# A change to a kernel

A Trainium2 kernel in raw Bass. Each change is traced through the code before it is run; then its result is given, and at the end why.

## The inputs

From the reference program:

~~~python
kernel_name = 'mk_lm_tower_d1_tok_ids1024_r4_bd6b4f'
~~~

The reference program's inputs, by name, type and shape:

~~~text
x: int32 [64, 128]
L0_tok_tw0: float32 [64, 256]
L0_tok_tw1: float32 [448, 256]
L0_tok_tw2: float32 [3584, 256]
L0_tok_tw3: float32 [46161, 256]
L0_tok_ts0: float32 [1, 256]
L0_tok_ts1: float32 [1, 256]
L0_tok_ts2: float32 [1, 256]
L0_tok_ts3: float32 [1, 256]
L0_attn_norm1_w: float32 [256]
L0_attn_in_proj_w: float32 [1064, 256]
L0_attn_conv_w: float32 [544, 1, 4]
L0_attn_conv_b: float32 [544]
L0_attn_A_param: float32 [8, 16]
L0_attn_dt_bias: float32 [8]
L0_attn_D_skip: float32 [8]
L0_attn_out_proj_w: float32 [256, 512]
L0_attn_out_proj_b: float32 [256]
L0_attn_norm2_w: float32 [256]
L0_attn_fc1_w: float32 [1024, 256]
L0_attn_fc1_b: float32 [1024]
L0_attn_fc2_w: float32 [256, 1024]
L0_attn_fc2_b: float32 [256]
L0_ffn_weight_int8: int8 [256, 256]
L0_ffn_weight_scale: float32 [256, 1]
L0_ffn_bias: float32 [256]
~~~

## The kernel

This version passes the check below. Parts that the changes do not touch are left out, as marked.

~~~python
from contextlib import ExitStack
import concourse.bass as bass
from concourse import mybir
from concourse.alu_op_type import AluOpType as ALU
ACT = mybir.ActivationFunctionType
AX = mybir.AxisListType
F32 = mybir.dt.float32
BF16 = mybir.dt.bfloat16
I32 = mybir.dt.int32
I8 = mybir.dt.int8
P = 128
SEQS, LEN, D = 64, 128, 256
# ... lines 13 to 23 left out
CH = 2
CL = LEN // CH
# ... lines 26 to 45 left out
        self.sem, self.per = sem, per
    def at(self, g, k=None):
        return g * self.per + (self.per if k is None else k)
def build(nc, a, out):
    with ExitStack() as ctx:
# ... lines 51 to 66 left out
        causal = sb("causal", [P, CH, CL])
# ... lines 68 to 103 left out
        with ExitStack() as part:
# ... lines 105 to 135 left out
            def _(sp):
# ... lines 137 to 141 left out
                for n, (src, np_, nr, _) in enumerate(tiles):
# ... lines 143 to 194 left out
            def _(dve):
# ... lines 196 to 230 left out
                for n, (_, np_, nr, tier) in enumerate(tiles):
# ... lines 232 to 297 left out
        X2 = sb("X2", [P, CL, 2, LANES])
        Gs = sb("Gs", [P, CL + 1, 2, LANES])
        stp = sb("stp", [P, 2, LANES])
        rm = sb("rm", [P, CL, LANES])
# ... lines 302 to 304 left out
        bk = sb("bk", [P, CL, LANES])
# ... lines 306 to 309 left out
        qbd = [sb(f"qbd{i}", [P, CH, 4, CL]) for i in range(2)]
        MT = [sb(f"MT{i}", [P, CH, 4, CL]) for i in range(2)]
        uT = sb("uT", [P, UT, TOK])
        utok = sb("utok", [P, G, DIN])
        sz = sb("sz", [P, UT, TOK])
        gl = [sb(f"gl{i}", [P, TOK]) for i in range(LEAD)]
        ssq = sb("ssq", [P, 6, G])
        half = sb("half", [P, G])
        eps5 = sb("eps5", [P, G])
        eps6 = sb("eps6", [P, G])
        st3 = sb("st3", [P, G, 6])
        mv3 = sb("mv3", [P, G, 2])
        mx3 = sb("mx3", [P, G])
        scan_rows = nc.dram_tensor("scan_rows", (SMALL, TOK), F32, kind="Internal").ap()
        begun = sem("begun")
        quant = signal("quant", 5 * G)
        bn = signal("bn", G)
        ln = signal("ln", 6)
        xr_ready = signal("xr_ready", G)
        xr_T = signal("xr_T", KD)
        xT_ready = signal("xT_ready", KD)
        small_mm = signal("small_mm", 1)
        tap0 = signal("tap0", 1)
        dt_in = signal("dt_in", 2)
        cv = signal("cv", TAPS - 1)
        bc_silu = signal("bc_silu", 1)
        bc_sq = signal("bc_sq", 1)
        dt_act = signal("dt_act", 2)
        ss_mm = signal("ss_mm", 1)
        nrm_act = signal("nrm_act", 2)
        nrm_dve = signal("nrm_dve", 3)
        d_ready = signal("d_ready", 1)
        bc_ready = signal("bc_ready", 1)
        d_stored = signal("d_stored", 16)
        bc_stored = signal("bc_stored", 16)
        d_in = signal("d_in", 16 * 4 * HG)
        b_in = signal("b_in", 16 * 2 * 4)
        c_in = signal("c_in", 16 * 2 * 4)
        x_ready = signal("x_ready", 4)
        bk_ready = signal("bk_ready", HG)
        rec = signal("rec", 2 * CL)
        sq_ready = signal("sq_ready", 1)
        kq = signal("kq", 11)
        inverted = signal("inverted", 1)
        k_ready = signal("k_ready", 3)
        q_ready = signal("q_ready", HG)
        u_mm = signal("u_mm", UT)
        u_tap0 = signal("u_tap0", UT)
        u_cv = signal("u_cv", UT * (TAPS - 1))
        u_ready = signal("u_ready", UT)
        z_mm = signal("z_mm", UT)
        z_ready = signal("z_ready", UT)
        u_T = signal("u_T", G)
        utok_ready = signal("utok_ready", G)
        stats_held = signal("stats_held", 2)
        xl_dve = signal("xl_dve", G)
        xl_ready = signal("xl_ready", 1)
        qbd_ready = signal("qbd_ready", 4 * HG * G)
        s_mm = signal("s_mm", HG * G)
        m_ready = signal("m_ready", HG * G)
        y_mm = signal("y_mm", HG * G)
        gate1 = signal("gate1", UT)
        yg_ready = signal("yg_ready", UT)
        o_mm = signal("o_mm", 2)
        x2_ready = signal("x2_ready", 2)
        ssq_ready = signal("ssq_ready", G)
        rsq = signal("rsq", 12)
        xm_ready = signal("xm_ready", G)
        xm_T = signal("xm_T", KD)
        xmT_ready = signal("xmT_ready", KD)
        f1_mm = signal("f1_mm", FT)
        gelu = signal("gelu", FT)
        f2_mm = signal("f2_mm", FT + 1)
        hx = signal("hx", 2)
        h2_ready = signal("h2_ready", 2)
        stats3 = signal("stats3", G)
        bn3 = signal("bn3", G)
        mu3_ready = signal("mu3_ready", 1)
        ln3 = signal("ln3", 2)
        x3 = signal("x3", G)
        mx = signal("mx", 2)
        def since(g, n=1):
# ... lines 392 to 401 stand in the diff
                lambda j: dve.tensor_scalar(v(j), v(j), tk(2, j), tk(3, j), ALU.min, ALU.max),
# ... lines 403 to 413 stand in the diff
                dve.bn_stats(st[:, j, :], rows(g, j))
            dve.drain()
            for j in range(G):
                dve.bn_aggr(mv[:, j, :], st[:, j, :]).then_inc(bn.sem, 1)
        def pool_norm_factors(pool, g):
            pool.wait_ge(bn.sem, bn.at(g))
            var = mv[:, :, 1]
            if since(g):
                pool.wait_ge(stats_held.sem, stats_held.at(g - 1))
                pool.wait_ge(xr_ready.sem, xr_ready.at(g - 1))
            pool.tensor_tensor(lnst[:, 0, :], var, eps5[:], ALU.add).then_inc(ln.sem, 1)
            pool.wait_ge(ln.sem, ln.at(g, 1))
            pool.tensor_tensor(lnst[:, 1, :], lnst[:, 0, :], half[:, 0:G], ALU.pow).then_inc(ln.sem, 1)
            pool.wait_ge(ln.sem, ln.at(g, 2))
            pool.tensor_tensor(lnst[:, 2, :], lnst[:, 1, :], lnst[:, 1, :], ALU.mult).then_inc(ln.sem, 1)
            pool.wait_ge(ln.sem, ln.at(g, 3))
            pool.tensor_tensor(lnst[:, 3, :], lnst[:, 2, :], var, ALU.mult).then_inc(ln.sem, 1)
            pool.wait_ge(ln.sem, ln.at(g, 4))
            pool.tensor_tensor(lnst[:, 3, :], lnst[:, 3, :], eps6[:], ALU.add).then_inc(ln.sem, 1)
            pool.wait_ge(ln.sem, ln.at(g, 5))
            pool.tensor_tensor(lnst[:, 4, :], lnst[:, 3, :], half[:, 0:G], ALU.pow).then_inc(ln.sem, 1)
        def dve_rms_rows(dve, g):
            if since(g):
                dve.wait_ge(xr_T.sem, xr_T.at(g - 1))
            if since(g, 3):
                dve.wait_ge(xm_T.sem, xm_T.at(g - 3))
            dve.wait_ge(ln.sem, ln.at(g))
            for j in range(G):
                dve.tensor_scalar(xr[:, j, :], rows(g, j), mv[:, j, 0:1], lnst[:, 1, j:j + 1],
                                  ALU.subtract, ALU.mult).then_inc(x3r.sem, 1)
            for j in range(G):
                dve.wait_ge(x3r.sem, x3r.at(g, j + 1))
                dve.tensor_scalar(xr[:, j, :], xr[:, j, :], lnst[:, 4, j:j + 1], None, ALU.mult) \
                    .then_inc(xr_ready.sem, 1)
        x3r = signal("xr_ln", G)
        def pe_transpose_rows(pe, g):
            pe.wait_ge(xr_ready.sem, xr_ready.at(g))
            if since(g, 2):
                pe.wait_ge(utok_ready.sem, utok_ready.at(g - 2))
            elif since(g):
                pe.wait_ge(bc_ready.sem, bc_ready.at(0))
                pe.wait_ge(d_ready.sem, d_ready.at(0))
            for k in range(KD):
                for j in range(G):
                    last = pe.transpose(tb[k][:, j * LEN:(j + 1) * LEN], xr[:, j, k * P:(k + 1) * P], ident[:])
                last.then_inc(xr_T.sem, 1)
        def act_rows_T(act, g):
            if since(g):
                act.wait_ge(z_mm.sem, z_mm.at(g - 1))
            for k in range(KD):
                act.wait_ge(xr_T.sem, xr_T.at(g, k + 1))
                act.activation(xT[:, k, :], tb[k][:, :], ACT.Copy).then_inc(xT_ready.sem, 1)
        def project(pe, dst, c0, c1, done):
            for k in range(KD):
                last = pe.matmul(dst, w_in[:, k, c0:c1], xT[:, k, :], start=(k == 0), stop=(k == KD - 1))
            last.then_inc(done, 1)
        def pe_small(pe, g):
            pe.wait_ge(xT_ready.sem, xT_ready.at(g))
            project(pe, tb[0][0:SMALL, :], 2 * DIN, 2 * DIN + SMALL, small_mm.sem)
        BC = slice(0, 2 * NST)
        DT = slice(2 * NST, SMALL)
        def act_small_in(act, g):
            ps = tb[0]
            act.wait_ge(small_mm.sem, small_mm.at(g))
            act.activation(bc[BC, :], ps[BC, :], ACT.Identity, bias=c("bc_bias", 0, BC), scale=c("bc_tap", TAPS - 1, BC)) \
                .then_inc(tap0.sem, 1)
            act.activation(bc[DT, :], ps[DT, :], ACT.Identity, bias=c("dt_bias", 0, DT)).then_inc(dt_in.sem, 1)
            act.activation(bsq[DT, :], ps[DT, :], ACT.Abs, bias=c("dt_bias", 0, DT)).then_inc(dt_in.sem, 1)
        def act_small_silu(act, g):
            act.wait_ge(cv.sem, cv.at(g))
            act.activation(bc[BC, :], bc[BC, :], ACT.Silu).then_inc(bc_silu.sem, 1)
            act.wait_ge(bc_silu.sem, bc_silu.at(g))
            act.activation(bsq[BC, :], bc[BC, :], ACT.Square).then_inc(bc_sq.sem, 1)
            act.wait_ge(dt_in.sem, dt_in.at(g))
            act.activation(bsq[DT, :], bsq[DT, :], ACT.Exp, scale=-1.0).then_inc(dt_act.sem, 1)
            act.wait_ge(dt_act.sem, dt_act.at(g, 1))
            act.activation(bsq[DT, :], bsq[DT, :], ACT.Ln, bias=1.0).then_inc(dt_act.sem, 1)
        def act_small_norm(act, g):
            act.wait_ge(ss_mm.sem, ss_mm.at(g))
            act.activation(nrm[:], tb[1][BC, :], ACT.Ln, bias=c("eps6", 0, BC)).then_inc(nrm_act.sem, 1)
# ... lines 494 to 507 left out
        def dve_d(dve, g):
            if since(g):
# ... lines 510 to 513 left out
        def dve_bc(dve, g):
            if since(g):
                dve.wait_ge(bc_stored.sem, bc_stored.at(g - 1))
            dve.wait_ge(nrm_act.sem, nrm_act.at(g))
            dve.scalar_tensor_tensor(bsq[BC, :], nrm[:], -0.5, nrm[:], ALU.mult, ALU.mult).then_inc(nrm_dve.sem, 1)
            dve.wait_ge(nrm_dve.sem, nrm_dve.at(g, 1))
            dve.scalar_tensor_tensor(bsq[BC, :], tb[1][BC, :], 1e-6, bsq[BC, :], ALU.add, ALU.mult) \
                .then_inc(nrm_dve.sem, 1)
            dve.wait_ge(nrm_dve.sem, nrm_dve.at(g, 2))
            dve.scalar_tensor_tensor(nrm[:], bsq[BC, :], 1.5, nrm[:], ALU.add, ALU.mult).then_inc(nrm_dve.sem, 1)
            dve.wait_ge(nrm_dve.sem, nrm_dve.at(g, 3))
            dve.tensor_tensor(bcd[BC, :], bc[BC, :], nrm[:], ALU.mult).then_inc(bc_ready.sem, 1)
        def sp_replicate(sp, g):
            sp.wait_ge(d_ready.sem, d_ready.at(g))
            if since(g):
# ... lines 529 to 538 left out
            if since(g):
# ... lines 540 to 543 left out
            if since(g):
# ... lines 545 to 549 left out
        def act_rep(act, g):
            if since(g):
# ... lines 552 to 558 left out
        def dve_bk(dve, g, hg):
            if hg == 0:
                if since(g):
# ... lines 562 to 567 left out
        def pool_recurrence(pool, g, steps):
            if steps[0] == 0:
                pool.wait_ge(x_ready.sem, x_ready.at(g))
                if since(g):
                    pool.wait_ge(kq.sem, kq.at(g - 1))
                    pool.wait_ge(k_ready.sem, k_ready.at(g - 1))
            for t in steps:
                if t:
                    pool.wait_ge(rec.sem, rec.at(g, 2 * t))
                pool.tensor_tensor(stp[:], Gs[:, t, ::-1, :], X2[:, t, :, :], ALU.mult).then_inc(rec.sem, 1)
                pool.wait_ge(rec.sem, rec.at(g, 2 * t + 1))
                pool.tensor_tensor(Gs[:, t + 1, :, :], Gs[:, t, :, :], stp[:], ALU.add).then_inc(rec.sem, 1)
        def act_squares(act, g):
            act.wait_ge(rec.sem, rec.at(g))
            act.wait_ge(bk_ready.sem, bk_ready.at(g))
            act.activation(X2[:, :, :, :], Gs[:, 1:, :, :], ACT.Square, scale=DOWN40).then_inc(sq_ready.sem, 1)
        def first(ap):
            return ap.rearrange("p t (s c) -> p c s t", c=CH)[:, 0]
        def second(ap):
            return ap.rearrange("p t (s c) -> p c s t", c=CH)[:, 1]
        def dve_keys(dve, g):
            dve.wait_ge(sq_ready.sem, sq_ready.at(g))
            dve.tensor_tensor(rm[:], X2[:, :, 0, :], X2[:, :, 1, :], ALU.add).then_inc(kq.sem, 1)
            if since(g):
                dve.wait_ge(s_mm.sem, s_mm.at(g - 1))
            dve.tensor_tensor(Kf[:, :, 0:CL], first(bk[:]), first(Gs[:, 0:CL, 1, :]), ALU.mult).then_inc(k_ready.sem, 1)
            dve.tensor_tensor(Kf[:, :, P + CL:2 * P], second(bk[:]), second(Gs[:, 0:CL, 1, :]), ALU.mult) \
# ... lines 595 to 597 left out
            dve.reciprocal(rm_end[:], lane0(rm[:, CL - 1, :])).then_inc(kq.sem, 1)
            dve.wait_ge(kq.sem, kq.at(g, 2))
            dve.scalar_tensor_tensor(ends[:, 0, :], lane0(Gs[:, CL, 1, :]), DOWN80, rm_end[:],
                                     ALU.mult, ALU.mult).then_inc(kq.sem, 1)
            dve.scalar_tensor_tensor(ends[:, 1, :], lane0(Gs[:, CL, 0, :]), DOWN80, rm_end[:],
                                     ALU.mult, ALU.mult).then_inc(kq.sem, 1)
            dve.wait_ge(c_in.sem, c_in.at(g))
            if since(g):
                dve.wait_ge(qbd_ready.sem, qbd_ready.at(g - 1))
            for hg in range(HG):
                dve.tensor_tensor(Qf[:, hg, :].rearrange("p (s t) -> p s t", t=CL),
                                  Gs[:, 1:, 0, hg * SC:(hg + 1) * SC].rearrange("p t s -> p s t"),
                                  c_rep[:].rearrange("p (s t) -> p s t", t=CL), ALU.mult).then_inc(kq.sem, 1)
# ... lines 611 to 618 left out
            t1 = X2[:].rearrange("p t a l -> p (t a l)")[:, 0:2 * SC * CL].rearrange("p (a s t) -> p a s t", a=2, s=SC)
            bcast = lambda i: ends[:, i, :].unsqueeze(2).to_broadcast([P, SC, CL])
            dve.tensor_tensor(t1[:, 0], first(Gs[:, 0:CL, 1, :]), bcast(2), ALU.mult).then_inc(kq.sem, 1)
            dve.tensor_tensor(t1[:, 1], first(Gs[:, 0:CL, 0, :]), bcast(3), ALU.mult).then_inc(kq.sem, 1)
# ... lines 623 to 625 left out
            dve.tensor_tensor(Kf[:, :, P:P + CL], first(bk[:]), t1[:, 0], ALU.mult).then_inc(k_ready.sem, 1)
        def dve_inverse(dve, g):
            dve.reciprocal(rm[:], rm[:]).then_inc(inverted.sem, 1)
        def dve_queries(dve, g):
            dve.wait_ge(inverted.sem, inverted.at(g))
            for hg in range(HG):
                q = Qf[:, hg, :].rearrange("p (s t) -> p s t", t=CL)
                dve.scalar_tensor_tensor(q, rm[:, :, hg * SC:(hg + 1) * SC].rearrange("p t s -> p s t"), DOWN80, q,
                                         ALU.mult, ALU.mult).then_inc(q_ready.sem, 1)
        def pe_u(pe, g):
            for f in range(UT):
                if since(g):
                    pe.wait_ge(gate1.sem, gate1.at(g - 1, f + 1))
                project(pe, pj[f][:, :], DIN + f * P, DIN + (f + 1) * P, u_mm.sem)
        def act_u_tap0(act, g):
            for f in range(UT):
                act.wait_ge(u_mm.sem, u_mm.at(g, f + 1))
                if since(g):
# ... lines 644 to 669 left out
        def act_silu_z(act, g, tiles):
            if tiles[0] == 0 and since(g):
# ... lines 672 to 686 left out
        def act_utok(act, g):
            if since(g):
# ... lines 689 to 692 left out
        def dve_hold_stats(dve, g):
            if since(g):
# ... lines 695 to 698 left out
        def dve_layer_norm(dve, g):
            dve.wait_ge(stats_held.sem, stats_held.at(g))
            if since(g):
# ... lines 702 to 710 left out
        def act_q_blocks(act, g, which):
            if which[0] == 0:
                act.wait_ge(q_ready.sem, q_ready.at(g))
                if since(g):
                    act.wait_ge(s_mm.sem, s_mm.at(g - 1))
            for i in which:
# ... lines 717 to 724 left out
        def pe_scores(pe, g, i):
# ... lines 726 to 730 left out
            elif since(g):
                pe.wait_ge(h2_ready.sem, h2_ready.at(g - 1, i + 1))
            for ch in range(CH):
                last = pe.matmul(sbk[i % 2][:, ch * 4 * CL:(ch + 1) * 4 * CL], Kf[:, hg * G + j, ch * P:(ch + 1) * P],
                                 qbd[i % 2][:, ch, :, :], start=True, stop=True)
            last.then_inc(s_mm.sem, 1)
        def dve_mask(dve, g, i):
# ... lines 738 to 740 left out
            elif since(g):
                dve.wait_ge(y_mm.sem, y_mm.at(g - 1))
            dve.tensor_tensor(MT[i % 2][:], sbk[i % 2][:, :].rearrange("p (c h t) -> p c h t", c=CH, h=4),
                              causal[:].unsqueeze(2).to_broadcast([P, CH, 4, CL]), ALU.mult).then_inc(m_ready.sem, 1)
        def pe_scan_out(pe, g, i):
            hg, j = divmod(i, G)
            pe.wait_ge(m_ready.sem, m_ready.at(g, i + 1))
            if i == 0:
                pe.wait_ge(utok_ready.sem, utok_ready.at(g))
                pe.wait_ge(z_ready.sem, z_ready.at(g))
                if since(g):
# ... lines 752 to 781 left out
        def act_sum_squares(act, g, n):
            if n == 0 and since(g):
# ... lines 784 to 824 left out
                act.activation(mT[:, k, :], sbk[k][:, :], ACT.Copy).then_inc(xmT_ready.sem, 1)
        def pe_fc1(pe, g, n, scanned):
            if n == 0:
                pe.wait_ge(xmT_ready.sem, xmT_ready.at(g))
            if n < 4:
                if scanned is not None:
                    pe.wait_ge(z_ready.sem, z_ready.at(scanned, n + 1))
            else:
                pe.wait_ge(gelu.sem, gelu.at(g, n - 3))
            for k in range(KD):
                last = pe.matmul(pj[n % 4][:, :], w_fc1[:, k, n * P:(n + 1) * P], mT[:, k, :],
                                 start=(k == 0), stop=(k == KD - 1))
            last.then_inc(f1_mm.sem, 1)
        def act_gelu(act, g, n):
            act.wait_ge(f1_mm.sem, f1_mm.at(g, n + 1))
            if n >= LEAD:
                act.wait_ge(f2_mm.sem, f2_mm.at(g, n - LEAD + 1))
            elif since(g):
                act.wait_ge(f2_mm.sem, f2_mm.at(g - 1))
            act.activation(gl[n % LEAD][:], pj[n % 4][:, :], ACT.Gelu_apprx_tanh, bias=c("fc1_bias", n)) \
                .then_inc(gelu.sem, 1)
        def pe_fc2(pe, g, n):
            if n == 0:
                pe.wait_ge(x2_ready.sem, x2_ready.at(g))
            pe.wait_ge(gelu.sem, gelu.at(g, n + 1))
            for j in range(G):
                last = pe.matmul(sbk[j // 2][:, (j % 2) * D:(j % 2 + 1) * D], gl[n % LEAD][:, j * LEN:(j + 1) * LEN],
                                 w_fc2[:, n, :], start=(n == 0 and j % 2 == 0), stop=(n == FT - 1),
                                 skip_group_check=True)
                if n == FT - 1 and j == 1:
                    last.then_inc(f2_mm.sem, 1)
            last.then_inc(f2_mm.sem, 1)
        def pool_residual(pool, g):
            pool.wait_ge(x2_ready.sem, x2_ready.at(g))
            pool.tensor_tensor(rows(g, 0, G), rows(g, 0, G), xl[:].rearrange("p j c -> p (j c)"), ALU.add) \
                .then_inc(hx.sem, 1)
            pool.drain()
            pool.tensor_tensor(rows(g, 0, G).rearrange("p (j c) -> p j c", j=G),
                               rows(g, 0, G).rearrange("p (j c) -> p j c", j=G),
                               fc2_b[:].unsqueeze(1).to_broadcast([P, G, D]), ALU.add).then_inc(hx.sem, 1)
        def dve_h2(dve, g):
            dve.wait_ge(hx.sem, hx.at(g))
            for n in range(2):
                dve.wait_ge(f2_mm.sem, f2_mm.at(g, FT + n))
                dve.tensor_tensor(rows(g, 2 * n, 2), sbk[n][:, :], rows(g, 2 * n, 2), ALU.add) \
                    .then_inc(h2_ready.sem, 1)
        def dve_stats3(dve, g, j):
            if j == 0:
                dve.drain()
            dve.bn_stats(st3[:, j, :], rows(g, j)).then_inc(stats3.sem, 1)
        def dve_mean3(dve, g):
            dve.drain()
            for j in range(G):
                dve.bn_aggr(mv3[:, j, :], st3[:, j, :]).then_inc(bn3.sem, 1)
            dve.wait_ge(bn3.sem, bn3.at(g))
            dve.tensor_copy(mu3[:, bass.ds(g * G, G)], mv3[:, :, 0]).then_inc(mu3_ready.sem, 1)
        def pool_rstd3(pool, g):
            pool.wait_ge(bn3.sem, bn3.at(g))
            if since(g):
                pool.wait_ge(ln3.sem, ln3.at(g - 1))
            pool.tensor_tensor(lnst[:, 5, :], mv3[:, :, 1], eps5[:], ALU.add).then_inc(ln3.sem, 1)
            pool.wait_ge(ln3.sem, ln3.at(g, 1))
            pool.tensor_tensor(rs3[:, bass.ds(g * G, G)], lnst[:, 5, :], half[:, 0:G], ALU.pow).then_inc(ln3.sem, 1)
        def dve_max3(dve, g, staged):
            dve.wait_ge(q_ready.sem, q_ready.at(staged))
            dve.wait_ge(ln3.sem, ln3.at(g))
            dve.wait_ge(mu3_ready.sem, mu3_ready.at(g))
            tmp3 = rm[:].rearrange("p t l -> p (t l)").rearrange("p (j c) -> p j c", j=G)
            for j in range(G):
                dve.tensor_scalar(tmp3[:, j, :], rows(g, j), mu3[:, bass.ds(g * G + j, 1)],
                                  rs3[:, bass.ds(g * G + j, 1)], ALU.subtract, ALU.mult).then_inc(x3.sem, 1)
            dve.wait_ge(x3.sem, x3.at(g))
            dve.tensor_reduce(mx3[:], tmp3, AX.X, ALU.max, apply_absolute_value=True).then_inc(mx.sem, 1)
            dve.wait_ge(mx.sem, mx.at(g, 1))
            dve.tensor_tensor(gmax[:], gmax[:], mx3[:], ALU.max).then_inc(mx.sem, 1)
        def turns(eng, turn):
            turn(0, True, False, False, True)
            turn(1, True, True, False, True)
            with eng.Fori(2, GROUPS - 1) as g:
                turn(g, True, True, True, True)
# ... lines 905 to 910 stand in the diff
                for f in range(UT):
                    if first and f == 2:
                        pe_transpose_rows(pe, g)
                    if second:
                        pe_z(pe, p, f)
                if third:
                    pe_mlp_T(pe, m)
                if first:
                    pe_small(pe, g)
                for n in range(FT + LEAD):
                    if third and n < FT:
                        pe_fc1(pe, m, n, p if second else None)
                    if second and n == FT + 1:
                        pe_u_T(pe, p, g if first else None, 0)
                        pe_u_T(pe, p, g if first else None, 1)
                    if third and n >= LEAD:
                        pe_fc2(pe, m, n - LEAD)
                    if first and n == 4:
                        pe_ss(pe, g)
                if second:
                    pe_u_T(pe, p, g if first else None, 2)
                    pe_u_T(pe, p, g if first else None, 3)
                    for i in range(HG * G):
                        pe_scores(pe, p, i)
                        if i:
                            pe_scan_out(pe, p, i - 1)
                    pe_scan_out(pe, p, HG * G - 1)
                if first:
                    pe_u(pe, g)
                if second:
                    pe_out(pe, p)
            turns(pe, turn)
        def act_turn(act):
            def turn(g, first, second, third, nxt):
                p, m = g - 1, g - 2
                if second:
                    act_silu_z(act, p, (0, 1))
                if third:
                    act_rms_rows(act, m, g if first else None)
                if second:
                    act_silu_z(act, p, (2,))
                if first:
                    act_rows_T(act, g)
                if second:
# ... lines 955 to 966 stand in the diff
                    if first and n == 3:
                        act_small_norm(act, g)
                    if first and n == 6:
                        act_rep(act, g)
                if second:
                    act_q_blocks(act, p, range(2))
                    act_utok(act, p)
                    act_q_blocks(act, p, range(2, HG * G))
                if first:
                    act_u_tap0(act, g)
                if first:
                    act_silu_u(act, g, (0, 1))
                if second:
                    act_sum_squares(act, p, 0)
                if first:
                    act_silu_u(act, g, (2,))
                if second:
                    act_sum_squares(act, p, 1)
                if first:
                    act_silu_u(act, g, (3,))
            turns(act, turn)
        def dve_turn(dve):
# ... lines 989 to 995 stand in the diff
                    dve_keys(dve, p)
                if first:
                    dve_d(dve, g)
                if second:
# ... lines 1000 to 1020 stand in the diff
                        dve_mean3(dve, m)
                if second:
                    dve_gate(dve, p)
                if first:
                    dve_conv_u(dve, g, (0, 1))
                if nxt:
                    dve_rms_rows(dve, g + 1)
                if second:
                    dve_x2(dve, p, 0)
                if first:
                    dve_conv_u(dve, g, (2,))
                if second:
                    dve_x2(dve, p, 1)
                if first:
                    dve_conv_u(dve, g, (3,))
                if second:
                    dve_rms(dve, p)
                if third:
                    dve_max3(dve, m, p if second else GROUPS - 1)
            dve_quantise(dve, 0)
            dve_row_stats(dve, 0)
            dve_rms_rows(dve, 0)
            turns(dve, turn)
        def pool_turn(pool):
            def turn(g, first, second, third, nxt):
                p, m = g - 1, g - 2
                if third:
# ... lines 1048 to 1057 stand in the diff
                    pool_recurrence(pool, g, range(CL // 2, CL))
            pool_norm_factors(pool, 0)
            turns(pool, turn)
        with nc.Block() as block:
            @block.sync
            def _(sp):
                def turn(g, first, second, third, nxt):
                    if first:
                        sp_replicate(sp, g)
                turns(sp, turn)
            @block.tensor
            def _(pe):
                pe_turn(pe)
            @block.scalar
            def _(act):
                act_turn(act)
            @block.vector
            def _(dve):
                dve.tensor_copy(Gs[:, 0, 0, :], c("part0").to_broadcast([P, LANES]))
                dve.tensor_copy(Gs[:, 0, 1, :], c("part1").to_broadcast([P, LANES]))
                dve.memset(Kf[:], 0.0)
                dve.memset(qbd[0][:], 0.0)
                dve.memset(qbd[1][:], 0.0)
                dve.memset(eps5[:], 1e-5)
                dve.memset(eps6[:], 1e-6)
                dve.memset(half[:], -0.5).then_inc(begun, 1)
                dve_turn(dve)
            @block.gpsimd
            def _(pool):
                pool.wait_ge(begun, 1)
                pool_turn(pool)
        stage.close()
        with ExitStack() as part:
            def tmp(name, shape, dt=F32):
                return part.enter_context(nc.sbuf_tensor(name, shape, dt))
            f32q = [tmp(f"f32q{i}", [P, G, D]) for i in range(2)]
            whole = [tmp(f"whole{i}", [P, G, D], BF16) for i in range(2)]
            wholeT = [tmp(f"wholeT{i}", [P, KD, TOK], BF16) for i in range(2)]
            accT = [tmp(f"accT{i}", [P, KD, TOK]) for i in range(2)]
            res = [tmp(f"res{i}", [P, G, D]) for i in range(2)]
            rs_q = tmp("rs_q", [P, SEQS])
            xmax = tmp("xmax", [P, 8])
            q_cols = tmp("q_cols", [P, 2, KD])
            shift = tmp("shift", [P, 2])
            q_cols_in = sem("q_cols_in")
            gm_max, gm_T, xs_step = sem("gm_max"), sem("gm_T"), sem("xs_step")
            rq = signal("rq", G)
            rounded = signal("rounded", 2)
            whole_ready = signal("whole_ready", 1)
            whole_T = signal("whole_T", 1)
            wT_ready = signal("wT_ready", 1)
            acc_mm = signal("acc_mm", KD)
            accT_ready = signal("accT_ready", KD)
            out_T = signal("out_T", 2)
            res_ready = signal("res_ready", 2)
            stored = [signal(f"stored{i}", 16) for i in range(2)]
            out_v = out.rearrange("b t c -> t b c")
            block = part.enter_context(nc.Block())
            def twice(eng, body):
                body(0, 0, 0)
                body(1, 1, 0)
                with eng.Fori(1, GROUPS // 2) as i:
                    body(i * 2, 0, i)
                    body(i * 2 + 1, 1, i)
            def later(i):
                return not isinstance(i, int) or i > 0
            @block.sync
            def _(sp):
                def store(g, b, i):
                    sp.wait_ge(res_ready.sem, res_ready.at(g))
                    sp.dma_start(out_v[:, bass.ds(g * G, G), :], res[b][:]).then_inc(stored[b].sem, 16)
                sp.dma_start(q_cols[:], a["q_cols"]).then_inc(q_cols_in, 16)
                twice(sp, store)
                for b in range(2):
                    sp.wait_ge(stored[b].sem, stored[b].at(GROUPS // 2 - 1))
            @block.tensor
            def _(pe):
                pe.wait_ge(gm_max, 1)
                pe.transpose(bank[0][0:1, 0:P], xmax[:, 0:1], ident[:]).then_inc(gm_T, 1)
                pe.wait_ge(gm_max, 2)
# ... lines 1138 to 1254 left out
def kernel(x, L0_tok_tw0, L0_tok_tw1, L0_tok_tw2, L0_tok_tw3, L0_tok_ts0, L0_tok_ts1, L0_tok_ts2, L0_tok_ts3,
# ... lines 1256 to 1292 left out
    s, t = np.arange(P)[:, None, None], np.arange(LEN).reshape(1, CH, CL)
# ... lines 1294 to 1321 left out
~~~

## The check

Each version is built for the chip and then run in the instruction-level simulator with its race detector on. The run must end, and the outputs must be finite and agree with the reference within bounds. A version can fail by a data race, a semaphore race, a deadlock, NaN or inf, wrong values, a read of memory that it has not written, or a refusal by the build. The simulator fills memory that was never written with NaN and refuses most reads of bytes that still belong to an earlier tile.

## Change 1, to the kernel above

~~~diff
--- before.py
+++ after.py
@@ -392,10 +392,10 @@
             return not isinstance(g, int) or g >= n
         def chunks(ap):
             return ap.rearrange("p (s t) -> p t s", t=CL)
-        def dve_quantise(dve, g):
+        def dve_quantise(dve, g, which=range(5)):
             tk = lambda i, j: tok[:, i, bass.ds(g * G + j, 1)]
             v = lambda j: MT[j // 2][:].rearrange("p c h t -> p (c h t)")[:, (j % 2) * D:(j % 2 + 1) * D]
-            if since(g, 3):
+            if which[0] == 0 and since(g, 3):
                 dve.wait_ge(y_mm.sem, y_mm.at(g - 3))
             steps = (
                 lambda j: dve.tensor_scalar(v(j), rows(g, j), tk(0, j), MAGIC, ALU.mult, ALU.add),
@@ -403,11 +403,11 @@
                 lambda j: dve.tensor_scalar(v(j), v(j), MAGIC, tk(1, j), ALU.subtract, ALU.mult),
                 lambda j: dve.tensor_tensor(v(j), v(j), rows(g, j), ALU.subtract),
                 lambda j: dve.scalar_tensor_tensor(rows(g, j), v(j), tk(4, j), rows(g, j), ALU.mult, ALU.add))
-            for n, step in enumerate(steps):
+            for n in which:
                 for j in range(G):
                     if n and j % 2 == 0:
                         dve.wait_ge(quant.sem, quant.at(g, (n - 1) * G + j + 2))
-                    step(j).then_inc(quant.sem, 1)
+                    steps[n](j).then_inc(quant.sem, 1)
         def dve_row_stats(dve, g):
             dve.drain()
             for j in range(G):
@@ -905,6 +905,7 @@
             turn(GROUPS - 1, True, True, True, False)
             turn(GROUPS, False, True, True, False)
             turn(GROUPS + 1, False, False, True, False)
+        QA, RS, SQ = 3, 2, -1
         def pe_turn(pe):
             def turn(g, first, second, third, nxt):
                 p, m = g - 1, g - 2
@@ -955,12 +956,14 @@
                     act_silu_z(act, p, (3,))
                 if third:
                     act_mlp_T(act, m)
+                if second and SQ < 0:
+                    act_squares(act, p)
                 if first:
                     act_small_in(act, g)
                 for n in range(FT):
                     if third:
                         act_gelu(act, m, n)
-                    if second and n == 0:
+                    if second and n == SQ:
                         act_squares(act, p)
                     if first and n == 1:
                         act_small_silu(act, g)
@@ -989,7 +992,7 @@
             def turn(g, first, second, third, nxt):
                 p, m = g - 1, g - 2
                 if nxt:
-                    dve_quantise(dve, g + 1)
+                    dve_quantise(dve, g + 1, range(0, QA))
                 if first:
                     dve_conv_small(dve, g)
                 if second:
@@ -1000,21 +1003,25 @@
                     dve_layer_norm(dve, p)
                 if first:
                     dve_hold_stats(dve, g)
+                if second:
+                    dve_inverse(dve, p)
+                if first:
+                    dve_bc(dve, g)
+                if second:
+                    dve_queries(dve, p)
                 if nxt:
-                    dve_row_stats(dve, g + 1)
-                if second:
-                    dve_inverse(dve, p)
-                if first:
-                    dve_bc(dve, g)
-                if second:
-                    dve_queries(dve, p)
+                    dve_quantise(dve, g + 1, range(QA, 5))
                 if third:
                     dve_h2(dve, m)
+                if second and nxt:
+                    dve.wait_ge(quant.sem, quant.at(g + 1))
                 for i in range(HG * G):
                     if second:
                         dve_mask(dve, p, i)
                     if third and i < G:
                         dve_stats3(dve, m, i)
+                    if nxt and i == RS:
+                        dve_row_stats(dve, g + 1)
                     if first and i in (G, G + 1):
                         dve_bk(dve, g, i - G)
                     if third and i == G + 2:
@@ -1048,10 +1055,10 @@
                     pool_residual(pool, m)
                 if second:
                     pool_out_bias(pool, p)
+                if first:
+                    pool_recurrence(pool, g, range(0, CL // 2))
                 if nxt:
                     pool_norm_factors(pool, g + 1)
-                if first:
-                    pool_recurrence(pool, g, range(0, CL // 2))
                 if third:
                     pool_rstd3(pool, m)
                 if first:
~~~

### Trace

1. The hunks, in order.
 - `dve_quantise` gains `which`; its y_mm wait is kept only when `which[0] == 0`. It touches MT[0], MT[1], rows and quant.
 - `steps[n]` replaces the enumeration over all five steps.
 - Constants `QA, RS, SQ = 3, 2, -1` are added.
 - ACT: `act_squares(p)` moves ahead of `act_small_in(g)`. It touches X2, Gs and sq_ready.
 - DVE: steps 0-2 of quantise(g+1) open the turn; steps 3-4 follow `dve_queries`; `dve_row_stats(g+1)` moves into the mask loop at i == 2; a wait on quant precedes the masks.
 - Pool: the first half of the recurrence goes ahead of `pool_norm_factors(g+1)`.

2. Quant counts. `signal("quant", 5 * G)` with G = 4 gives 20 per group. Steps 0-2 add 12. Step 3, j = 0 waits for `(3-1)*4+0+2` = 10 and j = 2 for 12; both are already issued increments of the same group. Step 4 waits for 14 and 16. The total is 20, as before, so `quant.at(g+1)` is met by the 20th increment. `range(3, 5)[0]` is 3, so only the first call takes the y_mm wait. These counts agree.

3. Can MT be overwritten between the two halves? Steps 0-2 leave values in MT that step 3 reads. `dve_mask(p, 0)` is the visible writer, and it comes after step 4 on DVE. The Trainium skill's VectorE page warns that the pipeline flush does not make same-engine visibility safe, so queue order alone is not enough. The added `dve.wait_ge(quant.sem, quant.at(g + 1))` closes step 4's reads before the mask writes.
 In turn 0 there is no mask. In turn GROUPS-1 onward nxt is False and no quantise is pending. The bodies of `dve_conv_small`, `dve_d`, `dve_hold_stats` and most of `dve_layer_norm` are left out; no printed line shows them using MT.

4. Can quantise write MT while PE reads it? Turn g, step 0 of g+1 waits y_mm.at(g-2), which is p-1, the last group masked. Turn 1: group 2 is below 3, and no mask has run. Turn 2: group 3 waits y_mm.at(0). The last call waits likewise. Step 0 against the previous quantise's step 4 reads: row_stats drains in between in every turn. Closed.

5. Row statistics. `dve_row_stats` reads rows(g+1) written by step 4. In turn 0 the quant wait is skipped since second is False, but `dve.drain()` stands first in `dve_row_stats`, which waits for the engine to go idle. It writes mv. Old mv readers are: pool for group g, finished because `dve_rms_rows(g)` waited ln.at(g); `dve_rms_rows(g)` itself; and `dve_hold_stats(g)`, still earlier on DVE and drained. `st` differs from `st3`, so the interleaved `dve_stats3` at i = 0..3 does not collide. The loop reaches i = 2 in every turn with nxt. Nothing is lost here.

6. The drain that left its old place. Two drains used to sit between `dve_hold_stats` and `dve_inverse`. Does `dve_inverse` need one? It reads and rewrites rm, written under kq 1 and read for rm_end under kq 2. `dve.wait_ge(kq.sem, kq.at(g, 2))` in `dve_keys` covers both.
 Does `dve_queries` need one for Qf? Printed kq increments are 1 (rm) + 1 (rm_end) + 2 (ends) + 2 (Qf, HG = 2) + 2 (t1) = 8 of 11; three lie in omitted lines. The Kf product reads t1[:, 0] after omitted lines 623-625, where a same-engine wait past the t1 writes would also pass the Qf counts. The printed `inverted` wait covers rm. That one wait is not visible, but t1 needs it in any order, and the Qf writes precede t1.
 `dve_bc` waits nrm_act, then nrm_dve between its own steps; bc comes from ACT. No reliance on the drain appears.

7. `act_squares` earlier. It waits rec.at(p) and bk_ready.at(p). rec(p) ends in pool turn p; bk_ready(p) comes from the DVE loop of turn p. Could either need ACT work of turn g? Pool turn p needs x_ready(p) from ACT turn p, bn(g) from DVE turn p, and bn3 from the same DVE loop. The masks in that loop need PE scores and ACT query blocks of turn p. All are issued before ACT turn g reaches the new place. X2 is overwritten only after pool's reads, by the rec wait. In turn GROUPS the call stands under `second`, so the last group is squared. In the loop `n == SQ` never holds, so it runs once per group.

8. Pool order and deadlock. Recurrence(g) first half waits x_ready(g), kq(p), k_ready(p). x_ready(g) comes from `act_rep` at n == 6 in ACT's loop, needing gelu 0..6, PE fc1/fc2, the `sp_replicate` loads of d and `dve_d`. On DVE `dve_d` precedes the mask loop and needs no ln(g+1). Then norm_factors(g+1) waits bn(g+1), issued after masks 0..2, which need s_mm(p); those need `act_q_blocks(p)`, which follows the ACT loop, and q_ready(p), ahead on DVE. `dve_h2` needs hx(m), and `pool_residual` still precedes the recurrence. `dve_rms_rows(g+1)` waits ln(g+1) only after the loop. `pool_rstd3` waits bn3(m), produced at i = 6 with no ln(g+1) need. `dve_bk`'s waits are left out, but dve_bk(g) stays in its place. No cycle is found.

9. Did recurrence(g) lean on the old bn(g+1) wait to order Gs against DVE reads? Gs is read by `dve_keys(p)` under kq and k_ready, both waited in full (11 and 3) when since(g); `act_squares`' read lies behind sq_ready, on which dve_keys waits. `dve_inverse` and `dve_queries` use rm and Qf only. For g = 0, the Gs[:, 0] seeds are covered by `pool_norm_factors(0)` ahead of `turns`, whose bn(0) follows drains. Closed.

10. lnst. Norm_factors(g+1) still waits stats_held(g) and xr_ready(g) before lnst[:, 0]; rstd3 uses column 5. No order between them changed.

11. Weighing: no new buffer, shape or semaphore arises, and values are computed by the same operations. The riskiest new access is `dve_mask(p, 0)` writing MT[0] just after step 4 reads it, closed by the added wait on quant.at(g+1). The remainder of risk lies in omitted bodies that might use MT as scratch. The forecast is a pass.

Verdict before the run: it passes the check (chance of passing: 86 in 100).

### Result

The version passed the check.

## Why change 1 passed

A near version failed with a data race:

~~~text
RaceCondition: Single-core race (core 0)
WRITE(MT0) without proper synchronization with prior op READ(MT0) which is DVE instruction #299, but this WRITE is only synchronized with DVE instructions through #298.
Prior Instruction I-3123 : DVE TensorScalarPtr wait:S[quant]>=54 out=[dt.float32@h_set+2048:[[16384, 128], [1, 256]]] in=[dt.float32@MT0_set:[[512, 128], [1, 256]], dt.float32@tok_set+264:[[320, 128], [1, 1]], dt.float32@h_set+2048:[[16384, 128], [1, 256]]] op0=AluOpType.mult reverse0=False op1=AluOpType.add reverse1=False apply_transpose=False is_tensor_scalar_addr=False is_scalar_tensor_tensor=True is_tensor_tensor_scan=False negate_second_output=False  update:S[quant]++1
[cut]
~~~

From that version to this one:

~~~diff
--- before.py
+++ after.py
@@ -1014,4 +1014,6 @@
                 if third:
                     dve_h2(dve, m)
+                if second and nxt:
+                    dve.wait_ge(quant.sem, quant.at(g + 1))
                 for i in range(HG * G):
                     if second:
~~~

The move opens one gap on DVE. `dve_quantise(dve, g + 1, range(QA, 5))` ends with step 4 reading MT, and `dve_mask(dve, p, 0)` then writes MT[0]. In the kernel before the change, `dve_row_stats(dve, g + 1)` stood between quantise and the masks, and its `dve.drain()` finished those reads. It now runs inside the loop at `i == RS`, after the masks for i = 0, 1 and 2.

The added `dve.wait_ge(quant.sem, quant.at(g + 1))` replaces that order. Step 4 supplies the last four of the 20 increments per group, so the wait covers all its reads.

The near version lacks only this wait. Its message shows the prior read carrying `wait:S[quant]>=54` on `h_set+2048`: with 20 per group, 54 = 2·20 + 14, so this is step 4, j = 0, of group 2 (the code puts a wait only before even j), and the row offset 2·4·256 = 2048 agrees; group 2 is quantised in turn 1. Step 4's later wait reaches only 56, which covers steps 0 to 3; 60 covers step 4. The writer is likely `dve_mask(dve, 0, 0)`; the message names only a WRITE to MT0.

The deciding rule, that an earlier read on DVE must be covered by a wait or an explicit drain before DVE overwrites the same bytes, comes from the message ("without proper synchronization") and the drains of the kernel before the change. The Trainium skill's VectorE page measures stale same-engine read-after-write, not this write-after-read.

The trace in hindsight. The forecast was right. Step 3 decided it: it asked whether the mask could overwrite MT before step 4 had read it, and closed it with the added wait, the exact line missing from the near version. Step 2's counts hold on recount: 12 increments, then waits for 10, 12, 14 and 16, total 20. Steps 3, 6 and 8 rested partly on left-out lines: MT as scratch in hidden bodies, the wait around `t1`, and the waits of `dve_bk`. The pass settles those doubts for the simulator, including the deadlock question; a run on the chip is not run.

To carry over. When a routine containing `drain()` moves later on a DVE queue, list the buffers read or written before its old place and overwritten (or, if written, read) before its new one, and check that a wait or an explicit drain now covers the final accesses, not just earlier steps.
